# A change to a kernel

A Trainium2 kernel in raw Bass. Each change is traced through the code before it is run; then its result is given, and at the end why.

## The inputs

From the reference program:

~~~python
kernel_name = 'mk_perceiver_d1_seqx_r8_b33bd4'
~~~

The reference program's inputs, by name, type and shape:

~~~text
x: float32 [4, 128, 128]
ctx_1024: float32 [4, 2048, 128]
L0_xattn_w_q: float32 [128, 1024]
L0_xattn_w_k: float32 [128, 1024]
L0_xattn_w_v: float32 [128, 1024]
L0_xattn_w_o: float32 [1024, 128]
L0_attn_W_Q: float32 [8, 128, 16]
L0_attn_W_K: float32 [8, 128, 16]
L0_attn_W_V: float32 [8, 128, 16]
L0_attn_W_G: float32 [128, 128]
L0_attn_W_O: float32 [128, 128]
L0_attn_gn_weight: float32 [128]
L0_attn_gn_bias: float32 [128]
L0_ffn_q_nw: float32 [255, 128]
L0_ffn_q_nb: float32 [255]
L0_ffn_q_w1: float32 [256, 128, 16]
L0_ffn_q_b1: float32 [256, 16]
L0_ffn_q_w2: float32 [256, 16, 128]
L0_ffn_q_b2: float32 [256, 128]
L0_ffn_k_nw: float32 [255, 128]
L0_ffn_k_nb: float32 [255]
L0_ffn_k_w1: float32 [256, 128, 16]
L0_ffn_k_b1: float32 [256, 16]
L0_ffn_k_w2: float32 [256, 16, 128]
L0_ffn_k_b2: float32 [256, 128]
L0_ffn_v_nw: float32 [255, 128]
L0_ffn_v_nb: float32 [255]
L0_ffn_v_w1: float32 [256, 128, 16]
L0_ffn_v_b1: float32 [256, 16]
L0_ffn_v_w2: float32 [256, 16, 128]
L0_ffn_v_b2: float32 [256, 128]
L0_ffn_f_nw: float32 [255, 128]
L0_ffn_f_nb: float32 [255]
L0_ffn_f_w1: float32 [256, 128, 16]
L0_ffn_f_b1: float32 [256, 16]
L0_ffn_f_w2: float32 [256, 16, 128]
L0_ffn_f_b2: float32 [256, 128]
~~~

## The kernel

This version passes the check below. Parts that the changes do not touch are left out, as marked.

~~~python
import concourse.bass as bass
from concourse import mybir
from contextlib import ExitStack
F32 = mybir.dt.float32
F32R = mybir.dt.float32r
I32 = mybir.dt.int32
ALU = mybir.AluOpType
ACT = mybir.ActivationFunctionType
AXX = mybir.AxisListType.X
P = 128
D = 128
B = 4
NK = 2048
H, DH = 16, 64
HEADS = B * H
PAIRS = HEADS // 2
PPB = H // 2
KT = NK // P
CH = 4
KPC = KT // CH
RH, RE = 8, 16
LEAVES, NODES, DEPTH, LW = 256, 255, 8, 16
W1 = D * LW
UP_ROW = W1 + LW
DOWN_ROW = W1 + D
EPS = 1e-5
QSCALE = DH ** -0.5
FSCALE = D ** -0.5
PE_AT = dict(of="PE", proj=44, xn1_t=46, qk=47, vg=48, score0=49, score1=50, yv=51, gated_t=53.5, wo=54, xf_t=57,
             logits=58, logits_v=59, qk_t=70, att=71, attp_t=72, attv=73, y_t=74, logits_f=75)
ACT_AT = dict(of="ACT", xn1_t=47, qk=48, vg=49, gated_t=54, xf_t=58, down0=64, down1=66, down2=68, qk_t=71,
              att=72, attp_t=73, y_t=75, gelu=86, down3=88)
DVE_AT = dict(of="DVE", x1=45, silu=49, decay0=50, decay1=51, norm=52, x2=55, xl=56, turns=59, route=59,
              route_v=61, hid0=63, hid1=65, out0=66, hid2=67, out1=68, out2=70, attmax=72, y=74, turns_f=76,
              route_f=77, hid3=85, out3=90)
POOL_AT = dict(of="Pool", xn1=45, rope=48, mask_q=48, gate=52, xl=55, xf=56, cur=57, gather_up01=59,
               gather_down01=59, up0=61, up1=63, gather_up2=64, down0=65, gather_down2=66, up2=66, down1=67, down2=69, cur_f=72, gather3=77,
               up3=81, down3=89)
BEFORE_LAST_AT = {
    ("PE", "qk_t"): 81.5, ("PE", "att"): 82, ("PE", "attp_t"): 83, ("PE", "attv"): 84, ("PE", "y_t"): 85,
    ("PE", "logits_f"): 85.5,
    ("ACT", "down1"): 74, ("ACT", "down2"): 74, ("ACT", "qk_t"): 82, ("ACT", "att"): 83, ("ACT", "attp_t"): 84,
    ("ACT", "y_t"): 85, ("ACT", "gelu"): 95, ("ACT", "down3"): 96,
    ("DVE", "out0"): 71, ("DVE", "hid2"): 71, ("DVE", "out1"): 78, ("DVE", "out2"): 81,
    ("DVE", "attmax"): 83, ("DVE", "y"): 85, ("DVE", "turns_f"): 86, ("DVE", "route_f"): 86, ("DVE", "hid3"): 94,
    ("DVE", "out3"): 96,
    ("Pool", "gather_down2"): 66, ("Pool", "down1"): 70, ("Pool", "down2"): 74, ("Pool", "cur_f"): 76,
    ("Pool", "gather3"): 86, ("Pool", "up3"): 90, ("Pool", "down3"): 94,
}
LAST_AT = {
    ("ACT", "down0"): 66, ("ACT", "down1"): 68, ("ACT", "down2"): 70, ("DVE", "hid2"): 65,
    ("Pool", "gather_up2"): 60, ("Pool", "up1"): 62, ("Pool", "gather_down01"): 63, ("Pool", "gather_down2"): 63,
    ("Pool", "up2"): 63,
}
LAST = max(int(u) for t in (PE_AT, ACT_AT, DVE_AT, POOL_AT) for u in t.values() if u != t["of"])
SLOTS = H * (B - 1) + LAST // 2 + 1
def steps_at(table, slot, place):
    moved = {B - 2: BEFORE_LAST_AT, B - 1: LAST_AT}
    return [(k, b) for b in range(B) for k, u in table.items()
            if k != "of" and 2 * H * b + moved.get(b, {}).get((table["of"], k), u) == 2 * slot + place]
def shares(b, t):
    if b == B - 1:
        return (11, 10, 0, False) if t < 3 else (8, 5, 6, False)
    if b == B - 2 and t:
        return (10 if t == 2 else LW), 8, 0, False
    return LW, LW // 2, 0, True
def query_pair(slot):
    return (slot + 2) // 2 if slot % 2 == 0 and (slot + 2) // 2 < PAIRS else None
def ot_pair(slot):
    return (slot - 6) // 2 if slot % 2 == 0 and 0 <= (slot - 6) // 2 < PAIRS else None
def o_pair(slot):
    return (slot - 5) // 2 if slot % 2 and 0 <= (slot - 5) // 2 < PAIRS else None
def wqk_pair(slot):
    return (slot + 3) // 2 if slot % 2 and (slot + 3) // 2 < PPB else None
def ring_items(slot):
    out = [("T", slot - 2, g) for g in range(CH)] if 0 <= slot - 2 < HEADS else []
    if any(pair(slot) is not None for pair in (query_pair, ot_pair, o_pair, wqk_pair)):
        out.append(("X", slot, 0))
    return out
RING, BY_DVE, BY_ACT = {}, {}, {}
for _slot in range(SLOTS):
    for _item in ring_items(_slot):
        RING[_item] = len(RING)
        if _item[0] == "T" or query_pair(_slot) is not None:
            BY_DVE[_item] = len(BY_DVE) + 1
        if _item[0] == "X" and any(pair(_slot) is not None for pair in (ot_pair, o_pair, wqk_pair)):
            BY_ACT[_item] = len(BY_ACT) + 1
RING_ORDER = list(RING)
def program(nc, x, ctx_rows, ctx_t, wq_t, wk_t, w_v, w_o, w_small, xpos, decay, head_mask, gn_wb, node_w,
            node_b, up_rows, down_rows, leaf_ids, ident_in, out):
    es = ExitStack()
    with es:
        def sb(name, shape, dt=F32):
            return es.enter_context(nc.sbuf_tensor(name, shape, dt))
        def pb(name, shape):
            return es.enter_context(nc.psum_tensor(name, shape, F32))
        def sem(name):
            return es.enter_context(nc.semaphore(name))
# ... lines 99 to 104 left out
        q_hi, q_lo = sb("q_hi", [P, 2, 2 * P], F32R), sb("q_lo", [P, 2, 2 * P], F32R)
        wqk_room = sb("wqk_room", [P, UP_ROW])
        wqk = wqk_room[:, 0:H * D].rearrange("p (h d) -> p h d", h=H)
        wv = sb("wv", [P, H * DH])
        wo = sb("wo", [P, PPB, D])
        x_sb = sb("x_sb", [P, B, D])
        xn_t = sb("xn_t", [P, B, P])
        av_sb = sb("av_sb", [P, 2 * P])
        o_sb = sb("o_sb", [P, 2, DH])
        ot_sb = sb("ot_sb", [P, PPB, P])
        chunk_max = sb("chunk_max", [P, 2, 2])
        neg_max = sb("neg_max", [P, HEADS])
        sums = sb("sums", [P, HEADS, 2])
        sum_all = sb("sum_all", [P, HEADS])
        rsum = sb("rsum", [P, HEADS])
        ident = sb("ident", [P, P])
# ... lines 121 to 130 left out
        var = sb("var", [P, RH])
        rstd = sb("rstd", [P, RH])
        half = sb("half", [P, 2, RH])
        x1, x2, xf, y = sb("x1", [P, D]), sb("x2", [P, D]), sb("xf", [P, D]), sb("y", [P, D])
        xn1_sb, tr_sb = sb("xn1_sb", [P, D]), sb("tr_sb", [P, 2, P])
        qk_ab, qk_x = sb("qk_ab", [P, 4, P]), sb("qk_x", [P, 2, P])
        qk_a, qk_b = qk_ab[:, 0:2, :], qk_ab[:, 2:4, :]
        xl = qk_b[:, 0, :]
        v_sb, silu = sb("v_sb", [P, D]), sb("silu", [P, D])
# ... lines 140 to 143 left out
        gate = ysq
        right = sb("right", [P, 3, NODES], I32)
        cur = sb("cur", [P, 3, LEAVES // 2])
        idx = sb("idx", [P, 4], I32)
        leaf = [sb("leaf0", [P, UP_ROW])] + [sb(f"leaf{i}", [P, DOWN_ROW]) for i in (1, 2, 3)]
        prob_room = prob[:].rearrange("p a k -> p (a k)")
        wq_rows, wk_rows = (leaf[i][0:DH, 0:H * D].rearrange("p (h d) -> p h d", h=H) for i in (0, 1))
        def by_head(w):
            return w.rearrange("(h p) d -> p h d", p=DH)
        def by_key_tile(chunk):
            return chunk.rearrange("p (k d) -> p k d", d=D)
        def up_rows_at(b, t):
            return wqk_room[:] if (b, t) == (B - 1, 2) else leaf[(0, 1, 0, 2)[t]][:, 0:UP_ROW]
        def down_rows_at(b, t):
            return prob_room[:, 0:DOWN_ROW] if (b, t) == (B - 1, 2) else leaf[(2, 3, 1, 3)[t]][:]
# ... lines 159 to 165 left out
        ps_ring = pb("ps_ring", [P, 2, 512])
        ps_av = pb("ps_av", [P, 512])
        ps_m = pb("ps_m", [P, 512])
        ps_rest = [ps_m[:]] * (B - 1) + [ps_s[:, 0:512]]
        names = """
            ld_x ld_wqk ld_st0 ld_st1 ld_st2 ld_st3 ld_wvo ld_rest got_up0 got_up1 got_up2
            got_up3 got_down0 got_down1 got_down2 got_down3 ct_hi_ready c_hi_ready stored
            var_ready rstd_ready xn_ready xnt_done xnt_ready ld_wqk_rest wqk_done wqk_ready
            q0_done q0_ready ct_split c_split s_done negmax_ready exp_done ring_filled ring_free
            ring_taken hi_done av_done av_taken dve_link pool_link proj_done xn1_ready xn1t_done
            xn1t_ready gatedt_ready xft_ready qkt_ready apt_ready yt_ready qk_done qk_copied
            qkx_ready qmask_ready vg_done v_ready eg_ready silu_ready rsum_ready sc_done
            sm_ready y_done gated_ready gatedt_done wo_done xf_ready xft_done lg_done mask_ready
# ... lines 179 to 181 left out
        S = {n: sem(n) for n in names}
        block = es.enter_context(nc.Block())
        def part(pair, kt):
            return (0, kt) if kt < KT // 2 else (1 + pair % 2, kt - KT // 2)
        def h_done(b, t):
            return (S["h_ready"], 3 * b + t + 1) if t < 3 else (S["gelu_done"], b + 1)
        def variances(b, i):
            return 2 + 4 * b + i
        def store(sp, b):
            sp.wait_ge(S["out_ready"], b + 1)
            sp.dma_start(out[b], res[:]).then_inc(S["stored"], 16)
        @block.sync
        def _(sp):
            def load_ct(i):
                b, c = i // CH, i % CH
                if b:
                    sp.wait_ge(S["c_split"], CH * (b - 1) + c + 1)
                sp.dma_start(stage[:, c, :], ctx_t[b, :, 512 * c:512 * (c + 1)]).then_inc(S[f"ld_st{c}"], 16)
            def load_c(i):
                b, c = i // CH, i % CH
                sp.wait_ge(S["ct_split"], i + 1)
                rows = ctx_rows[b, 512 * c:512 * (c + 1), :]
                sp.dma_start(by_key_tile(stage[:, c, :]), rows.rearrange("(k p) d -> p k d", p=P))\
                    .then_inc(S[f"ld_st{c}"], 16)
            sp.dma_start(x_sb[:], x.rearrange("b p d -> p b d")).then_inc(S["ld_x"], 16)
            for c in range(CH):
                load_ct(c)
            sp.dma_start(wq_rows[:, 4:H, :], by_head(wq_t)[:, 4:H, :]).then_inc(S["ld_wqk_rest"], 16)
            sp.dma_start(wk_rows[:, 4:H, :], by_head(wk_t)[:, 4:H, :]).then_inc(S["ld_wqk_rest"], 16)
            sp.dma_start(wv[:], w_v).then_inc(S["ld_wvo"], 16)
            sp.dma_start(wo[:], w_o.rearrange("(i p) n -> p i n", p=P)).then_inc(S["ld_wvo"], 16)
            sp.dma_start(wsm[:], w_small).then_inc(S["ld_rest"], 16)
            sp.dma_start(xp[:], xpos).then_inc(S["ld_rest"], 16)
            sp.dma_start(dec[:], decay).then_inc(S["ld_rest"], 16)
            sp.dma_start(hmask[:], head_mask).then_inc(S["ld_rest"], 16)
            sp.dma_start(gn[:], gn_wb.partition_broadcast(P)).then_inc(S["ld_rest"], 16)
            sp.dma_start(nw[:], node_w).then_inc(S["ld_rest"], 16)
            sp.dma_start(nb[:], node_b.partition_broadcast(P)).then_inc(S["ld_rest"], 16)
            sp.dma_start(lid[:], leaf_ids.partition_broadcast(P)).then_inc(S["ld_rest"], 16)
            for c in range(CH):
                load_c(c)
            for b in range(B):
                if b + 1 < B:
                    for c in range(CH):
                        load_ct(CH * (b + 1) + c)
                    for c in range(CH):
                        load_c(CH * (b + 1) + c)
                if b >= 1:
                    store(sp, b - 1)
            store(sp, B - 1)
            sp.wait_ge(S["stored"], 16 * B)
        @block.tensor
        def _(pe):
            def mm(o, l, r, start=True, stop=True):
                return nc.tensor.matmul(o, l, r, start=start, stop=stop)
            def ring_slot(item):
                i = RING[item]
                if i >= 2:
                    before = RING_ORDER[i - 2]
                    if before in BY_DVE:
                        pe.wait_ge(S["ring_free"], BY_DVE[before])
                    if before in BY_ACT:
                        pe.wait_ge(S["ring_taken"], BY_ACT[before])
                return ps_ring[:, i % 2, :]
            def rest(k, b):
                m, tr, xn1 = ps_rest[b], transposed[b], normed[b]
                if k == "proj":
                    pe.wait_ge(S["ring_taken"], BY_ACT[("X", H * b + 2 * (PPB - 1) + 6, 0)])
                    if b == B - 1:
                        pe.wait_ge(S["exp_done"], 2 * HEADS)
                    elif b >= 1:
                        pe.wait_ge(S["maskf_ready"], b)
                    for i in range(PPB):
                        last = mm(m[:, 0:P], ot_sb[:, i, :], wo[:, i, :], i == 0, i == PPB - 1)
                    last.then_inc(S["proj_done"], 1)
                elif k == "xn1_t":
                    pe.wait_ge(S["xn1_ready"], b + 1)
                    nc.tensor.transpose(m[:, P:2 * P], xn1, ident[:]).then_inc(S["xn1t_done"], 1)
                elif k == "qk":
                    pe.wait_ge(S["xn1t_ready"], b + 1)
# ... lines 262 to 334 left out
            def transposes(n, g):
                pe.wait_ge(S["exp_done"], 2 * n + g // 2 + 1)
                o = ring_slot(("T", n, g))
                for i in range(KPC):
                    k = (KPC * g + i) * P
                    last = nc.tensor.transpose(o[:, i * P:(i + 1) * P], prob[:, n % 2, k:k + P], ident[:])
                last.then_inc(S["ring_filled"], 1)
            def context_half(pair, half_no):
                b = pair // PPB
                pe.wait_ge(S["ring_free"], BY_DVE[("T", 2 * pair + 1, 2 * half_no + 1)])
                if pair % PPB == 0:
                    pe.wait_ge(S["c_split"], CH * b + 2 * (half_no + 1))
                if half_no == 0 and pair >= 1:
                    pe.wait_ge(S["av_taken"], pair)
                for kt in range(8 * half_no, 8 * half_no + 8):
                    pp, row = part(pair, kt)
                    first, end = kt == 0, kt == KT - 1
                    mm(ps_av[:, 0:2 * P], c_hi[:, kt, :], pt_hi[:, pp, row, :], first, False)
                    mm(ps_av[:, 0:2 * P], c_hi[:, kt, :], pt_lo[:, pp, row, :], False, False)
                    last = mm(ps_av[:, 0:2 * P], c_lo[:, kt, :], pt_hi[:, pp, row, :], False, end)
                last.then_inc(S["av_done"], 1)
            def queries(pair, o):
                for j in range(2):
                    last = mm(o[:, j * P:(j + 1) * P], wqk[:, (2 * pair + j) % H, :], xn_t[:, pair // PPB, :])
                return last
            def wqk_products(pair, o):
                for j in range(2):
                    last = mm(o[:, j * D:(j + 1) * D], wq_rows[:, 2 * pair + j, :], wk_rows[:, 2 * pair + j, :])
                return last
            pe.wait_ge(S["ld_wqk"], 48)
            wqk_products(0, ps_av[:, 0:2 * D])
            wqk_products(1, ps_av[:, 2 * D:4 * D]).then_inc(S["wqk_done"], 1)
            pe.wait_ge(S["xn_ready"], 1)
            for t in range(B):
# ... lines 369 to 373 left out
            for s in range(SLOTS):
# ... lines 375 to 383 left out
                    transposes(tr, 3)
                for k, b in steps_at(PE_AT, s, 0):
                    rest(k, b)
                if s % 2 and 0 <= (s - 3) // 2 < PAIRS:
                    context_half((s - 3) // 2, 0)
                if s % 2 == 0 and 0 <= (s - 4) // 2 < PAIRS:
                    context_half((s - 4) // 2, 1)
                for k, b in steps_at(PE_AT, s, 1):
                    rest(k, b)
                if ("X", s, 0) in RING:
                    o = ring_slot(("X", s, 0))
                    if query_pair(s) is not None:
                        if 2 <= query_pair(s) < PPB:
                            pe.wait_ge(S["ring_taken"], BY_ACT[("X", s - 1, 0)])
                        last = queries(query_pair(s), o)
                    if wqk_pair(s) is not None:
                        pe.wait_ge(S["ld_wqk_rest"], 32)
                        last = wqk_products(wqk_pair(s), o[:, P:3 * P])
                    if ot_pair(s) is not None:
                        pe.wait_ge(S["ring_taken"], BY_ACT[("X", s - 1, 0)])
                        last = nc.tensor.transpose(o[:, 256:256 + P], o_sb[:].rearrange("p a b -> p (a b)"), ident[:])
                    if o_pair(s) is not None:
                        pair = o_pair(s)
                        if pair == 0:
                            pe.wait_ge(S["ld_wvo"], 32)
                        pe.wait_ge(S["av_taken"], pair + 1)
                        for j in range(2):
                            h = (2 * pair + j) % H
                            last = mm(o[:, DH * j:DH * (j + 1)], av_sb[:, j * P:(j + 1) * P],
                                      wv[:, DH * h:DH * (h + 1)])
                    last.then_inc(S["ring_filled"], 1)
                for k, b in steps_at(PE_AT, s, 1.5):
                    rest(k, b)
        @block.scalar
        def _(act):
            def rest(k, b):
                m, tr, xn1 = ps_rest[b], transposed[b], normed[b]
                if k == "xn1_t":
                    if b == B - 1:
                        act.wait_ge(S["c_split"], CH * B)
                    act.wait_ge(S["xn1t_done"], b + 1)
                    nc.scalar.copy(tr[:, 0, :], m[:, P:2 * P]).then_inc(S["xn1t_ready"], 1)
                elif k == "qk":
                    act.wait_ge(S["qk_done"], b + 1)
                    nc.scalar.copy(qk_ab[:].rearrange("p a b -> p (a b)"), m).then_inc(S["qk_copied"], 1)
                elif k == "vg":
                    act.wait_ge(S["vg_done"], b + 1)
                    act.wait_ge(S["qkx_ready"], b + 1)
                    nc.scalar.copy(v_sb[:], m[:, 0:P]).then_inc(S["v_ready"], 1)
                    nc.scalar.copy(gate, m[:, P:2 * P])
                    nc.scalar.activation(silu[:], m[:, P:2 * P], ACT.Exp, scale=-1.0).then_inc(S["eg_ready"], 1)
                elif k == "gated_t":
                    act.wait_ge(S["gatedt_done"], b + 1)
                    nc.scalar.copy(tr[:, 1, :], m[:, P:2 * P]).then_inc(S["gatedt_ready"], 1)
                elif k == "xf_t":
                    act.wait_ge(S["xft_done"], b + 1)
                    nc.scalar.copy(tr[:, 0, :], m[:, 0:P]).then_inc(S["xft_ready"], 1)
                elif k == "qk_t":
                    act.wait_ge(S["qkt_done"], b + 1)
                    nc.scalar.copy(tr.rearrange("p a b -> p (a b)"), m[:, 0:2 * P])\
                        .then_inc(S["qkt_ready"], 1)
                elif k == "att":
                    act.wait_ge(S["nm_ready"], b + 1)
                    nc.scalar.activation(xn1, m[:, 2 * P:3 * P], ACT.Exp, bias=att_nm[:], scale=FSCALE,
                                         accum_out=att_sum[:]).then_inc(S["ap_ready"], 1)
                elif k == "attp_t":
                    act.wait_ge(S["apt_done"], b + 1)
                    nc.scalar.copy(tr[:, 0, :], m[:, 3 * P:4 * P]).then_inc(S["apt_ready"], 1)
                elif k == "y_t":
                    act.wait_ge(S["yt_done"], b + 1)
                    nc.scalar.copy(tr[:, 1, :], m[:, P:2 * P]).then_inc(S["yt_ready"], 1)
                elif k == "gelu":
                    act.wait_ge(S["ff_pre"], b + 1)
                    nc.scalar.activation(hid[:, 3, :], hid[:, 3, :], ACT.Gelu).then_inc(S["gelu_done"], 1)
            def down_part(b, t, second):
                if not second:
                    act.wait_ge(*h_done(b, t))
                    act.wait_ge(S[f"got_down{t}"], 16 * (b + 1))
                w, n = down_rows_at(b, t), shares(b, t)[1]
                for l in range(n // 4, n) if second else range(n // 4):
                    last = nc.scalar.activation(w[:, D * l:D * (l + 1)], w[:, D * l:D * (l + 1)], ACT.Copy,
                                                scale=hid[:, t, l:l + 1])
                if second:
                    last.then_inc(S["weighed"], 1)
            def upper_ct(i):
                b, c = i // CH, i % CH
                act.wait_ge(S[f"ld_st{c}"], 16 * (2 * b + 1))
                if b:
                    act.wait_ge(S["s_done"], CH * (H * b - 1) + c + 1)
                nc.scalar.copy(ct_hi[:, 512 * c:512 * (c + 1)], stage[:, c, :]).then_inc(S["ct_hi_ready"], 1)
            def upper_c(i):
                b, c = i // CH, i % CH
                act.wait_ge(S[f"ld_st{c}"], 16 * (2 * b + 2))
                if b:
                    act.wait_ge(S["av_done"], 2 * PPB * b - 1 + c // 2)
                nc.scalar.copy(c_hi[:, KPC * c:KPC * (c + 1), :], by_key_tile(stage[:, c, :]))\
                    .then_inc(S["c_hi_ready"], 1)
            act.dma_start(wq_rows[:, 0:4, :], by_head(wq_t)[:, 0:4, :]).then_inc(S["ld_wqk"], 16)
            act.dma_start(wk_rows[:, 0:4, :], by_head(wk_t)[:, 0:4, :]).then_inc(S["ld_wqk"], 16)
            act.dma_start(ident[:], ident_in).then_inc(S["ld_wqk"], 16)
            def wqk_scaled(first, count, src):
                return nc.scalar.activation(wqk[:, first:first + count, :], src.rearrange("p (h d) -> p h d", d=D),
                                            ACT.Copy, scale=QSCALE)
            upper_ct(0)
            upper_ct(1)
            act.wait_ge(S["wqk_done"], 1)
            wqk_scaled(0, 4, ps_av[:]).then_inc(S["wqk_ready"], 1)
            act.wait_ge(S["xnt_done"], 1)
            nc.scalar.copy(xn_t[:].rearrange("p b t -> p (b t)"), ps_m[:]).then_inc(S["xnt_ready"], 1)
            act.wait_ge(S["q0_done"], 1)
            nc.scalar.copy(q_hi[:, 0, :], ps_m[:, 0:2 * P]).then_inc(S["hi_done"], 1)
            for c in range(2, CH):
                upper_ct(c)
            for s in range(SLOTS):
# ... lines 498 to 505 left out
                if s % H == 0 and 0 < s // H < B:
                    upper_ct(CH * (s // H) + 2)
                    upper_ct(CH * (s // H) + 3)
                if ("X", s - 1, 0) in RING:
                    i = RING[("X", s - 1, 0)]
                    act.wait_ge(S["ring_filled"], i + 1)
                    if ot_pair(s - 1) is not None:
                        nc.scalar.copy(ot_sb[:, ot_pair(s - 1) % PPB, :], ps_ring[:, i % 2, 256:256 + P])\
                            .then_inc(S["ring_taken"], 1)
                    if query_pair(s - 1) is not None:
                        nc.scalar.copy(q_hi[:, query_pair(s - 1) % 2, :], ps_ring[:, i % 2, 0:2 * P])\
                            .then_inc(S["hi_done"], 1)
                    if wqk_pair(s - 1) is not None:
                        last = wqk_scaled(2 * wqk_pair(s - 1), 2, ps_ring[:, i % 2, P:3 * P])
                        if o_pair(s - 1) is None:
                            last.then_inc(S["ring_taken"], 1)
                    if o_pair(s - 1) is not None:
                        pair = o_pair(s - 1)
                        act.wait_ge(S["rsum_ready"], pair + 1)
                        for j in range(2):
                            last = nc.scalar.activation(o_sb[:, j, :], ps_ring[:, i % 2, DH * j:DH * (j + 1)],
                                                        ACT.Copy, scale=rsum[:, 2 * pair + j:2 * pair + j + 1])
                        last.then_inc(S["ring_taken"], 1)
                taken = (s - 5) // 2
                if s % 2 and 0 <= taken < PAIRS:
                    act.wait_ge(S["av_done"], 2 * taken + 2)
                    nc.scalar.copy(av_sb[:], ps_av[:, 0:2 * P]).then_inc(S["av_taken"], 1)
                for g in range(CH):
                    for k, b in steps_at(ACT_AT, s, 0):
# ... lines 535 to 554 left out
                        upper_c(CH * entry + 2 + g)
                for k, b in steps_at(ACT_AT, s, 1):
                    rest(k, b)
        @block.vector
        def _(dve):
            links = [0]
            his = [0]
            def link(ins):
                links[0] += 1
                ins.then_inc(S["dve_link"], 1)
                dve.wait_ge(S["dve_link"], links[0])
            def tt(o, a, b_, op):
                return nc.vector.tensor_tensor(o, a, b_, op)
            def statistics(src, eps, scale=1.0):
                link(nc.vector.bn_stats(st6[:, 0, :], src))
                link(nc.vector.bn_aggr(mv[:, 0, :], st6[:, 0, :]))
                nc.vector.tensor_scalar(var[:, 0:1], mv[:, 0, 1:2], scale, eps, ALU.mult, ALU.add)\
                    .then_inc(S["var_ready"], 1)
            def route(first, count):
                mine = cur[:, first:first + count, :]
                for level in range(DEPTH - 1, -1, -1):
                    n = 1 << level
                    by_node = mine.rearrange("p t (n w) -> p t n w", n=n)
                    if level == DEPTH - 1:
                        take = lid[:, 1:2, :].to_broadcast([P, count, LEAVES // 2])
                    else:
                        take = by_node[:, :, :, LEAVES // 4 // n]
                    link(nc.vector.copy_predicated(by_node[:, :, :, 0],
                                                   right[:, first:first + count, n - 1:2 * n - 1], take))
# ... lines 584 to 600 left out
            def leaf_output(b, t):
# ... lines 602 to 613 left out
                link(nc.vector.reduce_sum(tree[:, t, :], by_channel, axis=AXX))
                tt(tree[:, t, :], tree[:, t, :], rows[:, W1:DOWN_ROW], ALU.add).then_inc(S["leaf_taken"], 1)
            def groups(ap):
                return ap.rearrange("p (h v) -> p h v", h=RH)
            def rest(k, b):
                m, tr, xn1 = ps_rest[b], transposed[b], normed[b]
                if k == "x1":
                    dve.wait_ge(S["proj_done"], b + 1)
                    link(tt(x1[:], m[:, 0:P], x_sb[:, b, :], ALU.add))
                    statistics(x1[:], EPS)
                elif k == "silu":
                    dve.wait_ge(S["eg_ready"], b + 1)
                    link(nc.vector.tensor_scalar_add(silu[:], silu[:], 1.0))
                    link(nc.vector.reciprocal(silu[:], silu[:]))
                    tt(silu[:], gate, silu[:], ALU.mult).then_inc(S["silu_ready"], 1)
                elif k in ("decay0", "decay1"):
                    second = int(k == "decay1")
# ... lines 631 to 643 left out
                        .then_inc(S["var_ready"], 1)
                elif k == "x2":
                    dve.wait_ge(S["wo_done"], b + 1)
                    link(tt(x2[:], m[:, 2 * P:3 * P], x1[:], ALU.add))
                    statistics(x2[:], EPS)
                elif k == "xl":
                    dve.wait_ge(S["xl_ready"], b + 1)
# ... lines 651 to 715 left out
            def lower(n, g):
                i = RING[("T", n, g)]
                his[0] += 1
                dve.wait_ge(S["hi_done"], his[0])
                pp, row = part(n // 2, KPC * g)
                at = (slice(None), pp, slice(row, row + KPC), slice(P * (n % 2), P * (n % 2 + 1)))
                tt(pt_lo[at], ps_ring[:, i % 2, :].rearrange("p (k q) -> p k q", k=KPC), pt_hi[at].bitcast(F32),
                   ALU.subtract).then_inc(S["ring_free"], 1)
            def max_half(n, e):
                dve.wait_ge(S["s_done"], CH * n + 2 * e + 2)
                links[0] += 1
                nc.vector.reduce_max(chunk_max[:, n % 2, e:e + 1], ps_s[:, 1024 * e:1024 * (e + 1)], axis=AXX)\
                    .then_inc(S["dve_link"], 1)
            for s in range(SLOTS):
                n, tr = s, s - 2
                if query_pair(s - 1) is not None:
                    i, j = RING[("X", s - 1, 0)], query_pair(s - 1) % 2
                    his[0] += 1
                    dve.wait_ge(S["hi_done"], his[0])
                    tt(q_lo[:, j, :], ps_ring[:, i % 2, 0:2 * P], q_hi[:, j, :].bitcast(F32), ALU.subtract)\
                        .then_inc(S["ring_free"], 1)
                trs = 0 <= tr < HEADS
                if trs:
                    lower(tr, 0)
                    lower(tr, 1)
# ... lines 741 to 759 left out
        def _(pool):
            links = [0]
            def link(ins):
                links[0] += 1
                ins.then_inc(S["pool_link"], 1)
                pool.wait_ge(S["pool_link"], links[0])
            def root(column, n, src, sign=-1):
                return nc.gpsimd.tensor_tensor(rstd[:, column:column + n], src, half[:, int(sign > 0), 0:n], ALU.pow)
            def normalised(dst, src):
                return nc.gpsimd.tensor_scalar(dst, src, mv[:, 0, 0:1], rstd[:, 0:1], ALU.subtract, ALU.mult)
            def split_ct(i):
                c = i % CH
                o = slice(512 * c, 512 * (c + 1))
                pool.wait_ge(S["ct_hi_ready"], i + 1)
                nc.gpsimd.tensor_tensor(ct_lo[:, o], stage[:, i % CH, :], ct_hi[:, o].bitcast(F32), ALU.subtract)\
                    .then_inc(S["ct_split"], 1)
            def split_c(i):
                c = i % CH
                o = slice(KPC * c, KPC * (c + 1))
                pool.wait_ge(S["c_hi_ready"], i + 1)
                nc.gpsimd.tensor_tensor(c_lo[:, o, :], by_key_tile(stage[:, c, :]), c_hi[:, o, :].bitcast(F32),
                                        ALU.subtract)\
                    .then_inc(S["c_split"], 1)
            def gather_up(b, t):
                nc.gpsimd.indirect_dma_start(
                    out=up_rows_at(b, t), out_offset=None, in_=up_rows[t],
                    in_offset=bass.IndirectOffsetOnAxis(ap=idx[:, t:t + 1], axis=0),
                ).then_inc(S[f"got_up{t}"], 16)
            def gather_down(b, t):
                nc.gpsimd.indirect_dma_start(
                    out=down_rows_at(b, t), out_offset=None, in_=down_rows[t],
                    in_offset=bass.IndirectOffsetOnAxis(ap=idx[:, t:t + 1], axis=0),
                ).then_inc(S[f"got_down{t}"], 16)
            def up(b, t):
                n = shares(b, t)[0]
                src = (xf if t < 3 else y)[:].rearrange("p (o d) -> p o d", o=1).to_broadcast([P, n, D])
                pool.wait_ge(S[f"got_up{t}"], 16 * (b + 1))
                w = up_rows_at(b, t)[:, 0:n * D].rearrange("p (l d) -> p l d", l=n)
                nc.gpsimd.tensor_tensor(w, w, src, ALU.mult).then_inc(S["up_ready"], 1)
# ... lines 799 to 814 left out
            def rest(k, b):
                m, tr, xn1 = ps_rest[b], transposed[b], normed[b]
                last = b == B - 1
                if k == "xn1":
                    pool.wait_ge(S["var_ready"], variances(b, 0))
                    link(root(0, 1, var[:, 0:1]))
                    if b == B - 1:
                        pool.wait_ge(S["c_split"], CH * B)
                    normalised(xn1, x1[:]).then_inc(S["xn1_ready"], 1)
                elif k == "rope":
                    pool.wait_ge(S["qk_copied"], b + 1)
                    link(nc.gpsimd.tensor_tensor(qk_ab[:], qk_ab[:], xp[:], ALU.mult))
                    nc.gpsimd.tensor_tensor(qk_x[:], qk_a, qk_b, ALU.add).then_inc(S["qkx_ready"], 1)
                elif k == "mask_q":
                    pool.wait_ge(S["qkx_ready"], b + 1)
# ... lines 830 to 915 left out
def _xpos_tables(np):
# ... lines 917 to 920 left out
    scale = (base[None, :] ** (pos[:, None] / f(512.0))).astype(f)
# ... lines 922 to 924 left out
    sign = np.tile(np.array([-1.0, 1.0], f), half)
    out = []
    for trig, sg in ((cos, None), (sin, sign)):
        for sc in (scale, (f(1.0) / scale).astype(f)):
            t = np.repeat((trig * sc).astype(f), 2, axis=-1)
            t = t if sg is None else t * sg[None, :]
            out.append(np.tile(t.T, (RH, 1)))
    return np.ascontiguousarray(np.stack(out, 1).astype(f))
def _decay(np):
    f = np.float32
    lo, hi = np.log(1.0 / 32.0), np.log(1.0 / 512.0)
    gam = (f(1.0) - np.exp(np.linspace(lo, hi, RH).astype(f)).astype(f)).astype(f)
    n, m = np.arange(P)[None, :], np.arange(P)[:, None]
    e = (n - m).astype(f)[None] * np.log(gam).astype(f)[:, None, None]
    d = np.where((n >= m)[None], np.exp(np.minimum(e, 0)), 0.0).astype(f)
    return np.ascontiguousarray(d.transpose(1, 0, 2))
def kernel(**inputs):
# ... lines 942 to 948 left out
    wq, wk, wv = (heads(g[f"L0_attn_W_{c}"]) for c in "QKV")
    small = np.stack([wq, wk, wq[:, swap], wk[:, swap], wv, g["L0_attn_W_G"], g["L0_attn_W_O"]], 1)
    trees = "qkvf"
    def rows(t, n):
        w = g[f"L0_ffn_{t}_w{n}"]
        w = (w.transpose(0, 2, 1) if n == 1 else w).reshape(LEAVES, W1)
        return np.concatenate([w, g[f"L0_ffn_{t}_b{n}"]], 1)
# ... lines 956 to 978 left out
    ap = {k[:-5]: nc.dram_tensor(k, v.shape, mb.dt.from_np(v.dtype), kind="ExternalInput").ap()
          for k, v in arrays.items()}
    out = nc.dram_tensor("out_dram", (B, P, D), mb.dt.float32, kind="ExternalOutput").ap()
# ... lines 982 to 986 left out
~~~

## The check

Each version is built for the chip and then run in the instruction-level simulator with its race detector on. The run must end, and the outputs must be finite and agree with the reference within bounds. A version can fail by a data race, a semaphore race, a deadlock, NaN or inf, wrong values, a read of memory that it has not written, or a refusal by the build. The simulator fills memory that was never written with NaN and refuses most reads of bytes that still belong to an earlier tile.

## Change 1, to the kernel above

~~~diff
--- before.py
+++ after.py
@@ -26,31 +26,31 @@
 EPS = 1e-5
 QSCALE = DH ** -0.5
 FSCALE = D ** -0.5
-PE_AT = dict(of="PE", proj=44, xn1_t=46, qk=47, vg=48, score0=49, score1=50, yv=51, gated_t=53.5, wo=54, xf_t=57,
-             logits=58, logits_v=59, qk_t=70, att=71, attp_t=72, attv=73, y_t=74, logits_f=75)
-ACT_AT = dict(of="ACT", xn1_t=47, qk=48, vg=49, gated_t=54, xf_t=58, down0=64, down1=66, down2=68, qk_t=71,
-              att=72, attp_t=73, y_t=75, gelu=86, down3=88)
-DVE_AT = dict(of="DVE", x1=45, silu=49, decay0=50, decay1=51, norm=52, x2=55, xl=56, turns=59, route=59,
-              route_v=61, hid0=63, hid1=65, out0=66, hid2=67, out1=68, out2=70, attmax=72, y=74, turns_f=76,
-              route_f=77, hid3=85, out3=90)
-POOL_AT = dict(of="Pool", xn1=45, rope=48, mask_q=48, gate=52, xl=55, xf=56, cur=57, gather_up01=59,
-               gather_down01=59, up0=61, up1=63, gather_up2=64, down0=65, gather_down2=66, up2=66, down1=67, down2=69, cur_f=72, gather3=77,
-               up3=81, down3=89)
+PE_AT = dict(of="PE", xn1_t=42, qk=43, vg=44, score0=45, score1=46, yv=47, gated_t=49.5, wo=50, xf_t=53,
+             logits=54, logits_v=55, qk_t=66, att=67, attp_t=68, attv=69, y_t=70, logits_f=71)
+ACT_AT = dict(of="ACT", xn1_t=43, qk=44, vg=45, gated_t=50, xf_t=54, down0=60, down1=62, down2=64, qk_t=67,
+              att=68, attp_t=69, y_t=71, gelu=82, down3=84)
+DVE_AT = dict(of="DVE", x1=41, silu=45, decay0=46, decay1=47, norm=48, x2=51, xl=52, turns=55, route=55,
+              route_v=57, hid0=59, hid1=61, out0=62, hid2=63, out1=64, out2=66, attmax=68, y=70, turns_f=72,
+              route_f=73, hid3=81, out3=86)
+POOL_AT = dict(of="Pool", xn1=41, rope=44, mask_q=44, gate=48, xl=51, xf=52, cur=53, gather_up01=55,
+               gather_down01=55, up0=57, up1=59, gather_up2=60, down0=61, gather_down2=62, up2=62, down1=63, down2=65, cur_f=68, gather3=73,
+               up3=77, down3=85)
 BEFORE_LAST_AT = {
-    ("PE", "qk_t"): 81.5, ("PE", "att"): 82, ("PE", "attp_t"): 83, ("PE", "attv"): 84, ("PE", "y_t"): 85,
-    ("PE", "logits_f"): 85.5,
-    ("ACT", "down1"): 74, ("ACT", "down2"): 74, ("ACT", "qk_t"): 82, ("ACT", "att"): 83, ("ACT", "attp_t"): 84,
-    ("ACT", "y_t"): 85, ("ACT", "gelu"): 95, ("ACT", "down3"): 96,
-    ("DVE", "out0"): 71, ("DVE", "hid2"): 71, ("DVE", "out1"): 78, ("DVE", "out2"): 81,
-    ("DVE", "attmax"): 83, ("DVE", "y"): 85, ("DVE", "turns_f"): 86, ("DVE", "route_f"): 86, ("DVE", "hid3"): 94,
-    ("DVE", "out3"): 96,
-    ("Pool", "gather_down2"): 66, ("Pool", "down1"): 70, ("Pool", "down2"): 74, ("Pool", "cur_f"): 76,
-    ("Pool", "gather3"): 86, ("Pool", "up3"): 90, ("Pool", "down3"): 94,
+    ("PE", "qk_t"): 77.5, ("PE", "att"): 78, ("PE", "attp_t"): 79, ("PE", "attv"): 80, ("PE", "y_t"): 81,
+    ("PE", "logits_f"): 81.5,
+    ("ACT", "down1"): 70, ("ACT", "down2"): 70, ("ACT", "qk_t"): 78, ("ACT", "att"): 79, ("ACT", "attp_t"): 80,
+    ("ACT", "y_t"): 81, ("ACT", "gelu"): 91, ("ACT", "down3"): 92,
+    ("DVE", "out0"): 67, ("DVE", "hid2"): 67, ("DVE", "out1"): 74, ("DVE", "out2"): 77,
+    ("DVE", "attmax"): 79, ("DVE", "y"): 81, ("DVE", "turns_f"): 82, ("DVE", "route_f"): 82, ("DVE", "hid3"): 90,
+    ("DVE", "out3"): 92,
+    ("Pool", "gather_down2"): 62, ("Pool", "down1"): 66, ("Pool", "down2"): 70, ("Pool", "cur_f"): 72,
+    ("Pool", "gather3"): 82, ("Pool", "up3"): 86, ("Pool", "down3"): 90,
 }
 LAST_AT = {
-    ("ACT", "down0"): 66, ("ACT", "down1"): 68, ("ACT", "down2"): 70, ("DVE", "hid2"): 65,
-    ("Pool", "gather_up2"): 60, ("Pool", "up1"): 62, ("Pool", "gather_down01"): 63, ("Pool", "gather_down2"): 63,
-    ("Pool", "up2"): 63,
+    ("ACT", "down0"): 62, ("ACT", "down1"): 64, ("ACT", "down2"): 66, ("DVE", "hid2"): 61,
+    ("Pool", "gather_up2"): 56, ("Pool", "up1"): 58, ("Pool", "gather_down01"): 59, ("Pool", "gather_down2"): 59,
+    ("Pool", "up2"): 59,
 }
 LAST = max(int(u) for t in (PE_AT, ACT_AT, DVE_AT, POOL_AT) for u in t.values() if u != t["of"])
 SLOTS = H * (B - 1) + LAST // 2 + 1
@@ -66,24 +66,23 @@
     return LW, LW // 2, 0, True
 def query_pair(slot):
     return (slot + 2) // 2 if slot % 2 == 0 and (slot + 2) // 2 < PAIRS else None
-def ot_pair(slot):
-    return (slot - 6) // 2 if slot % 2 == 0 and 0 <= (slot - 6) // 2 < PAIRS else None
 def o_pair(slot):
     return (slot - 5) // 2 if slot % 2 and 0 <= (slot - 5) // 2 < PAIRS else None
 def wqk_pair(slot):
     return (slot + 3) // 2 if slot % 2 and (slot + 3) // 2 < PPB else None
 def ring_items(slot):
     out = [("T", slot - 2, g) for g in range(CH)] if 0 <= slot - 2 < HEADS else []
-    if any(pair(slot) is not None for pair in (query_pair, ot_pair, o_pair, wqk_pair)):
+    if any(pair(slot) is not None for pair in (query_pair, o_pair, wqk_pair)):
         out.append(("X", slot, 0))
     return out
+VALUE_PE = {2: "turn0", 4: "join0", 6: "turn1", 8: "join1", 10: "turn2", 12: "join2", 14: "turn3", 16: "join3"}
 RING, BY_DVE, BY_ACT = {}, {}, {}
 for _slot in range(SLOTS):
     for _item in ring_items(_slot):
         RING[_item] = len(RING)
-        if _item[0] == "T" or query_pair(_slot) is not None:
+        if _item[0] == "T" or query_pair(_slot) is not None or o_pair(_slot) is not None:
             BY_DVE[_item] = len(BY_DVE) + 1
-        if _item[0] == "X" and any(pair(_slot) is not None for pair in (ot_pair, o_pair, wqk_pair)):
+        if _item[0] == "X" and wqk_pair(_slot) is not None:
             BY_ACT[_item] = len(BY_ACT) + 1
 RING_ORDER = list(RING)
 def program(nc, x, ctx_rows, ctx_t, wq_t, wk_t, w_v, w_o, w_small, xpos, decay, head_mask, gn_wb, node_w,
@@ -105,13 +104,10 @@
         q_hi, q_lo = sb("q_hi", [P, 2, 2 * P], F32R), sb("q_lo", [P, 2, 2 * P], F32R)
         wqk_room = sb("wqk_room", [P, UP_ROW])
         wqk = wqk_room[:, 0:H * D].rearrange("p (h d) -> p h d", h=H)
-        wv = sb("wv", [P, H * DH])
-        wo = sb("wo", [P, PPB, D])
+        wvo = sb("wvo", [P, H, D])
         x_sb = sb("x_sb", [P, B, D])
         xn_t = sb("xn_t", [P, B, P])
         av_sb = sb("av_sb", [P, 2 * P])
-        o_sb = sb("o_sb", [P, 2, DH])
-        ot_sb = sb("ot_sb", [P, PPB, P])
         chunk_max = sb("chunk_max", [P, 2, 2])
         neg_max = sb("neg_max", [P, HEADS])
         sums = sb("sums", [P, HEADS, 2])
@@ -131,7 +127,7 @@
         var = sb("var", [P, RH])
         rstd = sb("rstd", [P, RH])
         half = sb("half", [P, 2, RH])
-        x1, x2, xf, y = sb("x1", [P, D]), sb("x2", [P, D]), sb("xf", [P, D]), sb("y", [P, D])
+        x2, xf, y = sb("x2", [P, D]), sb("xf", [P, D]), sb("y", [P, D])
         xn1_sb, tr_sb = sb("xn1_sb", [P, D]), sb("tr_sb", [P, 2, P])
         qk_ab, qk_x = sb("qk_ab", [P, 4, P]), sb("qk_x", [P, 2, P])
         qk_a, qk_b = qk_ab[:, 0:2, :], qk_ab[:, 2:4, :]
@@ -147,6 +143,9 @@
         idx = sb("idx", [P, 4], I32)
         leaf = [sb("leaf0", [P, UP_ROW])] + [sb(f"leaf{i}", [P, DOWN_ROW]) for i in (1, 2, 3)]
         prob_room = prob[:].rearrange("p a k -> p (a k)")
+        wo = leaf[2][0:DH, 0:H * D].rearrange("p (h n) -> p h n", h=H)
+        wv = leaf[3][:, 0:H * DH]
+        wv_t = leaf[3][0:DH, H * DH:H * DH + 4 * D].rearrange("p (h n) -> p h n", h=4)
         wq_rows, wk_rows = (leaf[i][0:DH, 0:H * D].rearrange("p (h d) -> p h d", h=H) for i in (0, 1))
         def by_head(w):
             return w.rearrange("(h p) d -> p h d", p=DH)
@@ -172,7 +171,7 @@
             got_up3 got_down0 got_down1 got_down2 got_down3 ct_hi_ready c_hi_ready stored
             var_ready rstd_ready xn_ready xnt_done xnt_ready ld_wqk_rest wqk_done wqk_ready
             q0_done q0_ready ct_split c_split s_done negmax_ready exp_done ring_filled ring_free
-            ring_taken hi_done av_done av_taken dve_link pool_link proj_done xn1_ready xn1t_done
+            ring_taken hi_done av_done av_taken dve_link pool_link wv_turned wvt_ready wvo_done wvo_ready xn1_ready xn1t_done
             xn1t_ready gatedt_ready xft_ready qkt_ready apt_ready yt_ready qk_done qk_copied
             qkx_ready qmask_ready vg_done v_ready eg_ready silu_ready rsum_ready sc_done
             sm_ready y_done gated_ready gatedt_done wo_done xf_ready xft_done lg_done mask_ready
@@ -208,8 +207,8 @@
                 load_ct(c)
             sp.dma_start(wq_rows[:, 4:H, :], by_head(wq_t)[:, 4:H, :]).then_inc(S["ld_wqk_rest"], 16)
             sp.dma_start(wk_rows[:, 4:H, :], by_head(wk_t)[:, 4:H, :]).then_inc(S["ld_wqk_rest"], 16)
-            sp.dma_start(wv[:], w_v).then_inc(S["ld_wvo"], 16)
-            sp.dma_start(wo[:], w_o.rearrange("(i p) n -> p i n", p=P)).then_inc(S["ld_wvo"], 16)
+            sp.dma_start(wv, w_v).then_inc(S["ld_wvo"], 16)
+            sp.dma_start(wo, by_head(w_o)).then_inc(S["ld_wvo"], 16)
             sp.dma_start(wsm[:], w_small).then_inc(S["ld_rest"], 16)
             sp.dma_start(xp[:], xpos).then_inc(S["ld_rest"], 16)
             sp.dma_start(dec[:], decay).then_inc(S["ld_rest"], 16)
@@ -245,16 +244,11 @@
                 return ps_ring[:, i % 2, :]
             def rest(k, b):
                 m, tr, xn1 = ps_rest[b], transposed[b], normed[b]
-                if k == "proj":
-                    pe.wait_ge(S["ring_taken"], BY_ACT[("X", H * b + 2 * (PPB - 1) + 6, 0)])
+                if k == "xn1_t":
                     if b == B - 1:
                         pe.wait_ge(S["exp_done"], 2 * HEADS)
                     elif b >= 1:
                         pe.wait_ge(S["maskf_ready"], b)
-                    for i in range(PPB):
-                        last = mm(m[:, 0:P], ot_sb[:, i, :], wo[:, i, :], i == 0, i == PPB - 1)
-                    last.then_inc(S["proj_done"], 1)
-                elif k == "xn1_t":
                     pe.wait_ge(S["xn1_ready"], b + 1)
                     nc.tensor.transpose(m[:, P:2 * P], xn1, ident[:]).then_inc(S["xn1t_done"], 1)
                 elif k == "qk":
@@ -361,6 +355,23 @@
                 for j in range(2):
                     last = mm(o[:, j * D:(j + 1) * D], wq_rows[:, 2 * pair + j, :], wk_rows[:, 2 * pair + j, :])
                 return last
+            def value_products(k):
+                i = int(k[4])
+                if k[:4] == "turn":
+                    if i == 0:
+                        pe.wait_ge(S["ld_wvo"], 32)
+                        pe.wait_ge(S["q0_ready"], 1)
+                    else:
+                        pe.wait_ge(S["wvo_ready"], i)
+                    for h in range(4):
+                        last = nc.tensor.transpose(ps_m[0:DH, h * D:(h + 1) * D],
+                                                   wv[:, DH * (4 * i + h):DH * (4 * i + h + 1)], ident[:])
+                    last.then_inc(S["wv_turned"], 1)
+                else:
+                    pe.wait_ge(S["wvt_ready"], i + 1)
+                    for h in range(4):
+                        last = mm(ps_m[:, h * D:(h + 1) * D], wv_t[:, h, :], wo[:, 4 * i + h, :])
+                    last.then_inc(S["wvo_done"], 1)
             pe.wait_ge(S["ld_wqk"], 48)
             wqk_products(0, ps_av[:, 0:2 * D])
             wqk_products(1, ps_av[:, 2 * D:4 * D]).then_inc(S["wqk_done"], 1)
@@ -384,6 +395,8 @@
                     transposes(tr, 3)
                 for k, b in steps_at(PE_AT, s, 0):
                     rest(k, b)
+                if s in VALUE_PE:
+                    value_products(VALUE_PE[s])
                 if s % 2 and 0 <= (s - 3) // 2 < PAIRS:
                     context_half((s - 3) // 2, 0)
                 if s % 2 == 0 and 0 <= (s - 4) // 2 < PAIRS:
@@ -398,19 +411,15 @@
                         last = queries(query_pair(s), o)
                     if wqk_pair(s) is not None:
                         pe.wait_ge(S["ld_wqk_rest"], 32)
-                        last = wqk_products(wqk_pair(s), o[:, P:3 * P])
-                    if ot_pair(s) is not None:
-                        pe.wait_ge(S["ring_taken"], BY_ACT[("X", s - 1, 0)])
-                        last = nc.tensor.transpose(o[:, 256:256 + P], o_sb[:].rearrange("p a b -> p (a b)"), ident[:])
+                        last = wqk_products(wqk_pair(s), o[:, 2 * P:4 * P])
                     if o_pair(s) is not None:
                         pair = o_pair(s)
-                        if pair == 0:
-                            pe.wait_ge(S["ld_wvo"], 32)
+                        if pair % 2 == 0 and pair < PPB:
+                            pe.wait_ge(S["wvo_ready"], pair // 2 + 1)
                         pe.wait_ge(S["av_taken"], pair + 1)
                         for j in range(2):
                             h = (2 * pair + j) % H
-                            last = mm(o[:, DH * j:DH * (j + 1)], av_sb[:, j * P:(j + 1) * P],
-                                      wv[:, DH * h:DH * (h + 1)])
+                            last = mm(o[:, j * P:(j + 1) * P], av_sb[:, j * P:(j + 1) * P], wvo[:, h, :])
                     last.then_inc(S["ring_filled"], 1)
                 for k, b in steps_at(PE_AT, s, 1.5):
                     rest(k, b)
@@ -484,6 +493,16 @@
             def wqk_scaled(first, count, src):
                 return nc.scalar.activation(wqk[:, first:first + count, :], src.rearrange("p (h d) -> p h d", d=D),
                                             ACT.Copy, scale=QSCALE)
+            def value_copy(k):
+                i = int(k[4])
+                if k[:4] == "turn":
+                    act.wait_ge(S["wv_turned"], i + 1)
+                    nc.scalar.copy(wv_t.rearrange("p h n -> p (h n)"), ps_m[0:DH, :])\
+                        .then_inc(S["wvt_ready"], 1)
+                else:
+                    act.wait_ge(S["wvo_done"], i + 1)
+                    nc.scalar.copy(wvo[:, 4 * i:4 * i + 4, :].rearrange("p h n -> p (h n)"), ps_m[:])\
+                        .then_inc(S["wvo_ready"], 1)
             upper_ct(0)
             upper_ct(1)
             act.wait_ge(S["wqk_done"], 1)
@@ -506,26 +525,14 @@
                 if s % H == 0 and 0 < s // H < B:
                     upper_ct(CH * (s // H) + 2)
                     upper_ct(CH * (s // H) + 3)
-                if ("X", s - 1, 0) in RING:
+                if s and (query_pair(s - 1) is not None or wqk_pair(s - 1) is not None):
                     i = RING[("X", s - 1, 0)]
                     act.wait_ge(S["ring_filled"], i + 1)
-                    if ot_pair(s - 1) is not None:
-                        nc.scalar.copy(ot_sb[:, ot_pair(s - 1) % PPB, :], ps_ring[:, i % 2, 256:256 + P])\
-                            .then_inc(S["ring_taken"], 1)
                     if query_pair(s - 1) is not None:
                         nc.scalar.copy(q_hi[:, query_pair(s - 1) % 2, :], ps_ring[:, i % 2, 0:2 * P])\
                             .then_inc(S["hi_done"], 1)
                     if wqk_pair(s - 1) is not None:
-                        last = wqk_scaled(2 * wqk_pair(s - 1), 2, ps_ring[:, i % 2, P:3 * P])
-                        if o_pair(s - 1) is None:
-                            last.then_inc(S["ring_taken"], 1)
-                    if o_pair(s - 1) is not None:
-                        pair = o_pair(s - 1)
-                        act.wait_ge(S["rsum_ready"], pair + 1)
-                        for j in range(2):
-                            last = nc.scalar.activation(o_sb[:, j, :], ps_ring[:, i % 2, DH * j:DH * (j + 1)],
-                                                        ACT.Copy, scale=rsum[:, 2 * pair + j:2 * pair + j + 1])
-                        last.then_inc(S["ring_taken"], 1)
+                        wqk_scaled(2 * wqk_pair(s - 1), 2, ps_ring[:, i % 2, 2 * P:4 * P]).then_inc(S["ring_taken"], 1)
                 taken = (s - 5) // 2
                 if s % 2 and 0 <= taken < PAIRS:
                     act.wait_ge(S["av_done"], 2 * taken + 2)
@@ -555,6 +562,8 @@
                         upper_c(CH * entry + 2 + g)
                 for k, b in steps_at(ACT_AT, s, 1):
                     rest(k, b)
+                if s in VALUE_PE:
+                    value_copy(VALUE_PE[s])
         @block.vector
         def _(dve):
             links = [0]
@@ -618,9 +627,8 @@
             def rest(k, b):
                 m, tr, xn1 = ps_rest[b], transposed[b], normed[b]
                 if k == "x1":
-                    dve.wait_ge(S["proj_done"], b + 1)
-                    link(tt(x1[:], m[:, 0:P], x_sb[:, b, :], ALU.add))
-                    statistics(x1[:], EPS)
+                    dve.wait_ge(S["ring_free"], BY_DVE[("X", H * b + 2 * PPB + 3, 0)])
+                    statistics(x_sb[:, b, :], EPS)
                 elif k == "silu":
                     dve.wait_ge(S["eg_ready"], b + 1)
                     link(nc.vector.tensor_scalar_add(silu[:], silu[:], 1.0))
@@ -644,7 +652,7 @@
                         .then_inc(S["var_ready"], 1)
                 elif k == "x2":
                     dve.wait_ge(S["wo_done"], b + 1)
-                    link(tt(x2[:], m[:, 2 * P:3 * P], x1[:], ALU.add))
+                    link(tt(x2[:], m[:, 2 * P:3 * P], x_sb[:, b, :], ALU.add))
                     statistics(x2[:], EPS)
                 elif k == "xl":
                     dve.wait_ge(S["xl_ready"], b + 1)
@@ -734,6 +742,19 @@
                     dve.wait_ge(S["hi_done"], his[0])
                     tt(q_lo[:, j, :], ps_ring[:, i % 2, 0:2 * P], q_hi[:, j, :].bitcast(F32), ALU.subtract)\
                         .then_inc(S["ring_free"], 1)
+                if o_pair(s - 1) is not None:
+                    pair, i = o_pair(s - 1), RING[("X", s - 1, 0)]
+                    mine = x_sb[:, pair // PPB, :]
+                    dve.wait_ge(S["ring_filled"], i + 1)
+                    dve.wait_ge(S["rsum_ready"], pair + 1)
+                    if wqk_pair(s - 1) is not None:
+                        dve.wait_ge(S["ring_taken"], BY_ACT[("X", s - 1, 0)])
+                    if pair % PPB:
+                        dve.wait_ge(S["ring_free"], BY_DVE[("X", s - 3, 0)])
+                    link(nc.vector.scalar_tensor_tensor(mine, ps_ring[:, i % 2, 0:P], rsum[:, 2 * pair:2 * pair + 1],
+                                                        mine, ALU.mult, ALU.add))
+                    nc.vector.scalar_tensor_tensor(mine, ps_ring[:, i % 2, P:2 * P], rsum[:, 2 * pair + 1:2 * pair + 2],
+                                                   mine, ALU.mult, ALU.add).then_inc(S["ring_free"], 1)
                 trs = 0 <= tr < HEADS
                 if trs:
                     lower(tr, 0)
@@ -820,7 +841,7 @@
                     link(root(0, 1, var[:, 0:1]))
                     if b == B - 1:
                         pool.wait_ge(S["c_split"], CH * B)
-                    normalised(xn1, x1[:]).then_inc(S["xn1_ready"], 1)
+                    normalised(xn1, x_sb[:, b, :]).then_inc(S["xn1_ready"], 1)
                 elif k == "rope":
                     pool.wait_ge(S["qk_copied"], b + 1)
                     link(nc.gpsimd.tensor_tensor(qk_ab[:], qk_ab[:], xp[:], ALU.mult))
~~~

### Trace

1. Hunks in order.
- All tables lose 4 units; `proj` goes; `LAST` 90→86, so `SLOTS` goes 94→92.
- `ot_pair` goes; `o_pair` items enter `BY_DVE`; `BY_ACT` keeps only `wqk_pair` items; `VALUE_PE` is new.
- `wvo` [P,16,128] replaces `wv`, `wo`, `o_sb`, `ot_sb`; `x1` goes. `wo` moves to `leaf[2][0:64, 0:2048]`, `wv` to `leaf[3][:, 0:1024]`, `wv_t` to `leaf[3][0:64, 1024:1536]`.
- Semaphores `wv_turned`, `wvt_ready`, `wvo_done`, `wvo_ready` are new and `proj_done` goes. The two loads are retargeted.
- PE: `xn1_t` takes over two `proj` waits; `value_products` writes `ps_m`; wqk products move to `o[:, 2P:4P]`; the o product becomes two 128-column blocks.
- ACT: `value_copy` is new; the o and ot copies go.
- DVE: two `scalar_tensor_tensor` per pair accumulate into `x_sb`; `x1`, `x2` read `x_sb`. Pool `xn1` reads `x_sb`.

2. Shapes. The turn transposes `wv[:, 64 cols]` [128,64] to `ps_m[0:64, h*128...]`; four fill one 2 KiB bank. The join multiplies lhsT `wv_t[:, h, :]` [64,128] by `wo[:, 4i+h, :]` [64,128], giving Wv_h·Wo_h [128,128]. Both operands start at partition 0. Each matmul is its own group, so clearing written bits in the shared bank harms nothing. `av_sb` block j as lhsT times `wvo[:, h, :]` gives [queries, 128]; scaling by `rsum` per partition and summing over heads equals the old projection plus residual. `leaf[3]` is 2176 wide, so 1536 fits. SBUF use shrinks.

3. Is `ps_m` free at slot 2? `turn0` waits `q0_ready` 1, the hand-over of the first queries from `ps_m`; its increment is left out. The batch-0 steps start at unit 41, slot 20, with `xn1_t` at slot 21. `VALUE_PE` ends at 16.
Turn i≥1 waits `wvo_ready` ≥ i, so the ACT read of the bank is over. Join i waits `wvt_ready` ≥ i+1. The ACT rewrite of `wv_t` follows its own wait `wvo_done` ≥ i. This closes both directions.

4. Is each head's product ready? Pair 0 (slot 5) waits `wvo_ready` 1, with join0 at slot 4. Pair 2 (slot 9) waits 2, pair 4 (slot 13) waits 3, pair 6 (slot 17) waits 4, with join3 at slot 16. Head group is 2p//4 = p//2, which agrees.

5. Does the value chain deadlock? PE slot 5 needs the ACT end of slot 4, which needs PE join0 in slot 4, which needs the ACT end of slot 2. At slot 16, could ACT be stuck in `upper_c` before the copy? `upper_c` for batch 1 waits `av_done` 15, from `context_half(7,0)`, which itself waits `av_taken` 7, given by ACT at slot 17. Those calls must therefore stand after slot 16 in ACT's order. No cycle.

6. Leaf reuse. Batch-0 gathers into `leaf[2]`, `leaf[3]` come first at unit 55, slot 27. They follow `xn1`, which follows `x1`, which waits `ring_free` of X(19), after the wait on `wvo_ready` 4. Ordered.

7. Ring counting. RING order is T(s-2,0..3), then X(s). DVE handles X(s-1) at the start of slot s, then T(s-2). The order matches `BY_DVE`. ACT increments `ring_taken` at X(1),3,...,11, six times, matching `BY_ACT`. The PE query wait for pair q reads `BY_ACT[X, 2q-3]`, and `wqk_pair(2q-3)` = q, so the key exists.

8. At slots 5, 7, 9, 11 X holds both o and wqk data in one bank. Can ACT and DVE collide there? ACT reads 2P:4P and increments `ring_taken`; DVE waits `ring_taken` at `BY_ACT[("X", s-1, 0)]` first. The Trainium skill's PSUM page makes two engines on one bank an error even at disjoint columns; this wait closes it.

9. Was the removed ACT wait on `ring_filled` guarding `av_sb`? ACT rewrites it for pair p at slot 2p+5, while PE read pair p-1 at slot 2p+3. ACT first waits `av_done` 2p+2, incremented by `context_half(p,1)` at PE slot 2p+4, later in PE's order. The TensorE page states that matmuls complete in program order. This also holds for pairs 29..31, where no query wait remains.

10. DVE accumulation. The first op of pair p waits `ring_free` of X(s-3), the previous pair's last op; the second follows `link`. One PSUM tensor input, one SBUF tensor, one pointer scalar: legal. For pair%8 == 0 the slice is untouched input; its early readers feed `xn_ready` and the queries, which precede the o product.
`x1` at unit 41, slot 16b+20 place 1, waits X(16b+19), pair 8b+7. For b=3 that is X(67), pair 31, handled at slot 68 just before. Pool reads after `var_ready`.

11. The wait `rsum_ready` ≥ pair+1 moves from ACT to DVE. Could DVE be its own producer at a later point? The producer lies in left-out lines. The old ACT consumer stood at the same slot s; exps for heads 2p, 2p+1 are five and four slots earlier. Nothing printed shows a cycle.

12. Did `proj` shield `xn1`? Formerly Pool's write followed `maskf_ready`. Now it follows X(16b+19). The previous batch's `attp_t`, unit 68, runs at PE slot 16(b-1)+34 = 16b+18, before that matmul; PE order and `ring_filled` close it for b=1,2. Batch 3 uses `normed[3]` with its `c_split` wait kept. The bank waits for `ps_m` and `ps_s` now stand in `xn1_t`, the first writer.

13. The uniform shift keeps batch-to-batch distances and parity. Against unshifted work: `xn1` is at 16e+4 for the next entry e, after the context splits needed at 16e+3. Last-batch gathers at slots 76 and 77 follow the last query (60) and transposes (65). `BEFORE_LAST` ends at 32+46=78 and base unit 86 at slot 91, within 92. The store of batch 0 comes earlier, helping SP.

14. Edge s=0: `wqk_pair(-1)` is 1, hence `if s and`; `o_pair(-1)` gives None through 0 <=. Fine.

15. No fault was found. The riskiest new access is the DVE read of the o columns beside ACT's read of the same bank, closed by `dve.wait_ge(S["ring_taken"], BY_ACT[("X", s - 1, 0)])`. The remaining doubt is the unseen `rsum_ready` producer. The forecast is a pass.

Verdict before the run: it passes the check (chance of passing: 84 in 100).

### Result

The version passed the check. It also gave the right result on a Trainium2 chip.

## Why change 1 passed

A near version failed with a data race:

~~~text
PsumBankConflict: PSUM bank conflict (core 0): PE WRITE(ps_m) and the earlier PE WRITE(ps_m) both use PSUM bank 7, partitions 0-31, and nothing orders them: the earlier instruction is PE instruction #155 and engine PE is only synchronized with PE instructions through #137. PSUM collision: two Tensor Engine matmuls from different row tiles (stationary operands at SBUF partitions 0 and 64, tiling mode 64x128) write the same PSUM bank quadrant (partitions 0-127 and 0-127) without ordering. The PE array runs different row tiles of one tiling mode concurrently; on trn2 this is NRT error 1004 (PSUM_COLLISION) at 4 or more fp32 columns per matmul and silently wrong sums at 1-2 columns.
[cut]
~~~

From that version to this one (the hunks that bear on the fault; 2 others are left out):

~~~diff
--- before.py
+++ after.py
@@ -144,7 +144,7 @@
         leaf = [sb("leaf0", [P, UP_ROW])] + [sb(f"leaf{i}", [P, DOWN_ROW]) for i in (1, 2, 3)]
         prob_room = prob[:].rearrange("p a k -> p (a k)")
-        wv = leaf[2][:, 0:H * DH]
-        wo = leaf[2][:, H * DH:2 * H * DH].rearrange("p (i n) -> p i n", i=PPB)
-        wv_t = leaf[3][:, 0:H * DH].rearrange("p (i n) -> p i n", i=PPB)
+        wo = leaf[2][0:DH, 0:H * D].rearrange("p (h n) -> p h n", h=H)
+        wv = leaf[3][:, 0:H * DH]
+        wv_t = leaf[3][0:DH, H * DH:H * DH + 4 * D].rearrange("p (h n) -> p h n", h=4)
         wq_rows, wk_rows = (leaf[i][0:DH, 0:H * D].rearrange("p (h d) -> p h d", h=H) for i in (0, 1))
         def by_head(w):
@@ -209,5 +209,5 @@
             sp.dma_start(wk_rows[:, 4:H, :], by_head(wk_t)[:, 4:H, :]).then_inc(S["ld_wqk_rest"], 16)
             sp.dma_start(wv, w_v).then_inc(S["ld_wvo"], 16)
-            sp.dma_start(wo, w_o.rearrange("(i p) n -> p i n", p=P)).then_inc(S["ld_wvo"], 16)
+            sp.dma_start(wo, by_head(w_o)).then_inc(S["ld_wvo"], 16)
             sp.dma_start(wsm[:], w_small).then_inc(S["ld_rest"], 16)
             sp.dma_start(xp[:], xpos).then_inc(S["ld_rest"], 16)
@@ -363,16 +363,13 @@
                         pe.wait_ge(S["q0_ready"], 1)
                     else:
-                        pe.wait_ge(S["wvo_ready"], 2)
-                    for p in range(4):
-                        last = nc.tensor.transpose(ps_m[:, p * P:(p + 1) * P], wv[:, P * (4 * i + p):P * (4 * i + p + 1)],
-                                                   ident[:])
+                        pe.wait_ge(S["wvo_ready"], i)
+                    for h in range(4):
+                        last = nc.tensor.transpose(ps_m[0:DH, h * D:(h + 1) * D],
+                                                   wv[:, DH * (4 * i + h):DH * (4 * i + h + 1)], ident[:])
                     last.then_inc(S["wv_turned"], 1)
                 else:
-                    pe.wait_ge(S["wvt_ready"], i // 2 + 1)
-                    if i % 2:
-                        pe.wait_ge(S["wvo_ready"], i)
+                    pe.wait_ge(S["wvt_ready"], i + 1)
                     for h in range(4):
-                        own = slice(DH * (h % 2), DH * (h % 2 + 1))
-                        last = mm(ps_m[:, h * D:(h + 1) * D], wv_t[own, 2 * i + h // 2, :], wo[own, 2 * i + h // 2, :])
+                        last = mm(ps_m[:, h * D:(h + 1) * D], wv_t[:, h, :], wo[:, 4 * i + h, :])
                     last.then_inc(S["wvo_done"], 1)
             pe.wait_ge(S["ld_wqk"], 48)
@@ -501,5 +498,5 @@
                 if k[:4] == "turn":
                     act.wait_ge(S["wv_turned"], i + 1)
-                    nc.scalar.copy(wv_t[:, 4 * i:4 * i + 4, :].rearrange("p i n -> p (i n)"), ps_m[:])\
+                    nc.scalar.copy(wv_t.rearrange("p h n -> p (h n)"), ps_m[0:DH, :])\
                         .then_inc(S["wvt_ready"], 1)
                 else:
~~~

The easiest place to break was the new product of value and output weights in `ps_m`. Each of the four joins issues four matmuls with 64-row stationary operands, and these four write one PSUM bank back to back with no wait between them.

The near version took `wv_t[own, ...]` with `own = slice(DH * (h % 2), DH * (h % 2 + 1))`, so successive matmuls started at partitions 0 and 64. Its message names exactly that: "stationary operands at SBUF partitions 0 and 64, tiling mode 64x128", both writing `ps_m`, bank 7. It names the earlier write only as PE instruction #155, but in the changed code the join loop is the only writer of `ps_m` whose stationary operand can start at partition 64.

The rule comes from the message and from the Trainium skill's PSUM page: two row tiles of one tiling mode may run at once, and their writes to one bank and quadrant must be ordered. Issue order on the tensor queue is not enough there.

This version cuts `wo` and `wv_t` from `leaf[2][0:DH, ...]` and `leaf[3][0:DH, ...]`, and `mm(ps_m[:, h * D:(h + 1) * D], wv_t[:, h, :], wo[:, 4 * i + h, :])` always starts at partition 0. All joins use one row tile. The turns read all 128 partitions, and `wvt_ready` and `wvo_ready` separate turns from joins.

A second bank hazard, ACT beside DVE in one ring bank, is closed by `dve.wait_ge(S["ring_taken"], BY_ACT[("X", s - 1, 0)])`.

The trace in hindsight. The forecast was right. Step 2 held the deciding fact, "Both operands start at partition 0", but drew only shape legality and written bits from it; the row-tile rule was never named, and step 15 put the ring bank first.

Step 13 names only the last-batch gathers at slots 76 and 77. These include the two that reuse `wqk_room` (`gather_up2`, slot 76) and `prob_room` (`gather_down2`, slot 77), and both come after slot 65. The other last-batch gathers include `gather_up01` at unit 55, slot 75, and `gather3` at unit 73, slot 84.

Step 5 inferred where the left-out `upper_c` calls stand, step 3 left the `q0_ready` increment open, and step 11 rested on unseen exps and the unseen `rsum_ready` producer. The pass settles these for the simulator, and the correct chip result agrees.

To carry over. When small-K matmuls of one tiling mode are added that share a PSUM bank and quadrant without a wait between them, check the start partition of each stationary operand: starts at 0 and 64 are different row tiles, and queue order does not order their writes.
